# A change to a kernel

A Trainium2 kernel in raw Bass. Each change is traced through the code before it is run; then its result is given, and at the end why.

## The inputs

From the reference program:

~~~python
kernel_name = 'mk_gnn_resnorm_d2_gnn_r8_1b3ecb'
~~~

The reference program's inputs, by name, type and shape:

~~~text
x: float32 [6250, 256]
src: int32 [200000]
dst: int32 [200000]
edge_weight: float32 [200000]
node_vec: float32 [6250]
L0_gnn_gat_w: float32 [256, 256]
L0_gnn_gat_a_src: float32 [4, 64]
L0_gnn_gat_a_tgt: float32 [4, 64]
L0_gnn_gat_b: float32 [256]
L0_gnn_ln_local_g: float32 [256]
L0_gnn_ln_local_b: float32 [256]
L0_gnn_ln_global_g: float32 [256]
L0_gnn_ln_global_b: float32 [256]
L0_gnn_ln2_g: float32 [256]
L0_gnn_ln2_b: float32 [256]
L0_gnn_in_proj_w: float32 [512, 256]
L0_gnn_conv_w: float32 [256, 4]
L0_gnn_conv_b: float32 [256]
L0_gnn_x_proj_w: float32 [48, 256]
L0_gnn_dt_proj_w: float32 [256, 16]
L0_gnn_dt_proj_b: float32 [256]
L0_gnn_A_log: float32 [256, 16]
L0_gnn_D_param: float32 [256]
L0_gnn_out_proj_w: float32 [256, 256]
L0_gnn_wl: float32 [256, 256]
L0_gnn_wg: float32 [256, 256]
L0_gnn_ff1_w: float32 [512, 256]
L0_gnn_ff1_b: float32 [512]
L0_gnn_ff2_w: float32 [256, 512]
L0_gnn_ff2_b: float32 [256]
L1_gnn_W: float32 [256, 256]
L1_gnn_b: float32 [256]
L1_gnn_gamma: float32 [256]
L1_gnn_beta: float32 [256]
~~~

## The kernel

This version passes the check below. Parts that the changes do not touch are left out, as marked.

~~~python
from contextlib import ExitStack
import concourse.bass as bass
from concourse import mybir
F32 = mybir.dt.float32
BF16 = mybir.dt.bfloat16
I32 = mybir.dt.int32
ALU = mybir.AluOpType
ACT = mybir.ActivationFunctionType
AX = mybir.AxisListType
N, E, D = 6250, 200000, 256
HEADS, HD = 4, 64
TP = 125
TILES = N // TP
# ... lines 14 to 24 left out
CH = 250
# ... lines 26 to 47 left out
class Parts:
# ... lines 49 to 54 left out
    def sem(self, name):
        self.sems.append(self.nc.alloc_semaphore(self.prefix + name))
# ... lines 57 to 60 left out
def rsqrt(v, link, out, value, half, square):
    MAGIC, STEPS = float(0x5F3759DF), 3
    link(v.tensor_scalar(out.bitcast(I32), value.bitcast(I32), 1, None, ALU.logical_shift_right))
    v.tensor_scalar(half, value, -0.5, None, ALU.mult)
    link(v.tensor_scalar(out.bitcast(I32), out.bitcast(I32), -1.0, MAGIC, ALU.mult, ALU.add))
    for _ in range(STEPS):
        link(v.tensor_tensor(square, out, out, ALU.mult))
        link(v.tensor_tensor(square, square, half, ALU.mult))
        link(v.scalar_tensor_tensor(out, square, 1.5, out, ALU.add, ALU.mult))
def tables_block(nc, A, S, K):
    G = 5
    GN = G * TP
    with ExitStack() as stack:
# ... lines 74 to 99 left out
        PAIRS = TILES // G // 2
# ... lines 101 to 160 left out
            @block.scalar
            def _(act):
                act.wait_ge(vw_done, 1)
                act.wait_ge(weights_in, 48)
                act.copy(waug[:, :, D:], psw[:, :, :]).then_inc(vw_copied, 1)
                def step(i, first):
                    for par in range(2):
                        if not first:
                            act.wait_ge(rows_out[par], i * 16)
                            act.wait_ge(rows_maxed, i * 2 + par - 1)
                        for j in range(G):
                            act.wait_ge(proj_done, i * (2 * G) + par * G + j + 1)
                            act.copy(rows[:, par, j], psr[j][:, :]).then_inc(proj_copied, 1)
                step(0, True)
                with act.Fori(1, PAIRS) as i:
                    step(i, False)
            @block.vector
            def _(v):
                link = Link(v, link_v)
                v.wait_ge(const_in, 64)
                v.wait_ge(dst_in, 16)
                v.tensor_reduce(lowhigh[:, 0], dst2[:, :, :], axis=AX.X, op=ALU.min)
                link(v.tensor_reduce(lowhigh[:, 1], dst2[:, :, :], axis=AX.X, op=ALU.max))
                v.tensor_tensor(span[:, :], lowhigh[:, 1], lowhigh[:, 0], ALU.subtract).then_inc(span_ready, 1)
                v.memset(K.acc[:, :, :], 0.0)
                link(v.memset(smax5[:, :, :], NEG))
                def row_max(i, first):
                    link.restart()
                    for par in range(2):
                        v.wait_ge(proj_copied, i * (2 * G) + (par + 1) * G)
                        v.tensor_copy(K.tgt[:, bass.ds((i * 2 + par) * G, G)], rows[:, par, :, ROW:])
                        v.tensor_tensor(smax5[:, :, :], smax5[:, :, :], rows[:, par, :, D:D + HEADS], ALU.max).then_inc(rows_maxed, 1)
                        v.wait_ge(rows_maxed, i * 2 + par + 1)
                v.memset(pad[:, :], 0.0).then_inc(pad_ready, 1)
                row_max(0, True)
                with v.Fori(1, PAIRS) as i:
                    row_max(i, False)
                link.restart()
                v.tensor_reduce(smax1[:, :], smax5[:, :, :].rearrange("p g h -> p h g"), axis=AX.X, op=ALU.max).then_inc(smax_ready, 1)
                v.wait_ge(span_in, 16)
                link(v.tensor_reduce(widest[:, :], spanrow[:, :], axis=AX.X, op=ALU.max))
                link(v.tensor_scalar(reach[:, :], K.steps[:, :], widest[:, 0:1], None, ALU.is_le))
                link(v.tensor_reduce(nrounds[:, :], reach[:, :], axis=AX.X, op=ALU.add))
                link(v.tensor_copy(K.rounds[:, :], nrounds[:, :]))
        M.close()
def local_block(nc, A, S, K):
    SLOTS = 3
    HALF = KB // 2
    HC = 16
    HSTEPS = E // TP // HC
    HPER = 5
    HBLOCKS = HSTEPS // HPER
    RT = 5
    LONGEST = 1600
    LOG1P = [-0.0031760570127516985, 0.019542528316378593, -0.05637361481785774, 0.10543623566627502, -0.1526966691017151,
             0.1966327428817749, -0.24951615929603577, 0.33329710364341736, -0.49999892711639404, 1.0]
    PROJECT, GATES, SCAN, LEAVE = range(4)
    TURNS = NCH + LEAVE
    BC = 32
    WEIGHED, JOINED = 2, 2
    def order():
        def whole(s):
            for part in ("score", "weigh", "sum"):
                yield part, s, 0
        yield "prepare", 0, 0
        s = 0
        for b in range(HBLOCKS):
            h = b * HPER
            yield "score", s, 0
            yield "count", h, 0
            yield "count", h + 1, 0
            yield "weigh", s, 0
            yield "count", h + 2, 0
            yield "count", h + 3, 0
            yield "sum", s, 0
            yield "count", h + 4, 0
            s += 1
        yield "degrees", 0, 0
        yield from whole(s)
        yield "keys", 0, 0
        yield from whole(s + 1)
        yield from whole(s + 2)
        s += 3
        for t in range(0, TILES, 2):
            yield "score", s, 0
            yield "rank", t, 0
            yield "weigh", s, 0
            yield "rank", t + 1, 0
            yield "sum", s, 0
            s += 1
        yield "enter", 0, 0
        yield from whole(s)
        yield from whole(s + 1)
        s += 2
        rest = [part for q in range(s, NSB) for part in whole(q)]
        rest += [("weigh", NSB, 0), ("sum", NSB, 0), ("weigh", NSB + 1, 0), ("sum", NSB + 1, 0)]
        units = [(i, n) for i in range(TURNS) for n in range(DSTATE)]
        assert len(rest) <= len(units)
        at = 0
        for j, (i, n) in enumerate(units):
            yield "unit", i, n
            while at < (j + 1) * len(rest) // len(units):
                yield rest[at]
                at += 1
    def pieces_of(t):
        out = []
        for first, end, op in ((0, t * TP, ALU.is_le), (t * TP, N, ALU.is_lt)):
            count = -(-(end - first) // LONGEST)
            for j in range(count):
                out.append((first + (end - first) * j // count, first + (end - first) * (j + 1) // count, op))
        return out
    with ExitStack() as stack:
        M = Parts(nc, stack, "loc_")
        base = M.sb("base", [128, NSB])
        base_i = M.sb("base_i", [1, NSB], I32)
        src = M.sb("src", [EP, NSB * KB], I32)
        rel = M.sb("rel", [EP, NSB * KB])
        pen = M.sb("pen", [EP, NSB, KB], BF16)
        rows = M.sb("rows", [EP, SLOTS, KB, ROW + 1])
        sel = M.sb("sel", [EP, 4, KB, W])
        dstrow = M.sb("dstrow", [BOTH, 2, HALF * EP], I32)
        selT = M.sb("selT", [BOTH, 2, HALF * EP], BF16)
        tscore = M.sb("tscore", [BOTH, 4, 2, SPLITS, 2 * HEADS], BF16)
        pidx2 = M.sb("pidx2", [BOTH, 1])
        stack_id = M.sb("stack_id", [BOTH, W])
        part = M.sb("part", [BOTH, 2, ROW + 1])
        score = M.sb("score", [EP, KB, HEADS])
        leaky = M.sb("leaky", [EP, 4, KB, HEADS])
        expo = M.sb("expo", [EP, KB, HEADS])
        masked = M.sb("masked", [EP, 4, KB, HEADS])
        emax = M.sb("emax", [EP, 4, KB, HEADS])
        emax1 = M.sb("emax1", [EP, 1])
        emaxall = M.sb("emaxall", [TP, EP])
        degrow = M.sb("degrow", [TILES, TP])
        noise = M.sb("noise", [TILES, TP])
        keyrow = M.sb("keyrow", [TILES, TP])
        keycol = M.sb("keycol", [TP, TILES])
        tri = M.sb("tri", [TP, TP])
        total = M.sb("total", [TP, RT])
        smaller = M.sb("smaller", [TP, TILES, 8])
        with ExitStack() as early:
            H = Parts(nc, early, "loc_")
            srcs = H.sb("srcs", [TP, E // TP], I32)
            hi = H.sb("hi", [TP, E // TP], I32)
            lo = H.sb("lo", [TP, E // TP], I32)
            hi_b = H.sb("hi_b", [TP, E // TP], BF16)
            lo_b = H.sb("lo_b", [TP, E // TP], BF16)
            place = H.sb("place", [TP, LO, HC], BF16)
            ohhi = H.sb("ohhi", [TP, 2, HI, HC], BF16)
            ohlo = H.sb("ohlo", [TP, 2, LO, HC], BF16)
            far = H.sb("far", [EP, NSB * KB])
            hist = H.sb("hist", [HI, LO])
            counts = H.sb("counts", [LO, HI])
            split = H.sb("split", [TP, TILES, SPLITS, 2 * HEADS], BF16)
            limit = H.sb("limit", [TP, TILES, HEADS])
            left = H.sb("left", [TP, TILES, 2 * HEADS])
            both = H.sb("both", [TP, TILES, 2, HEADS])
            smaxall = H.sb("smaxall", [EP, TP * HEADS])
        with ExitStack() as early:
            H = Parts(nc, early, "loc_")
            keys = H.sb("keys", [TP, N])
            seen = H.sb("seen", [TP, LONGEST], BF16)
            xrows = H.sb("xrows", [TP, 2, RT, D])
        in_w = M.sb("in_w", [128, 2, 2 * D])
        x_w = M.sb("x_w", [128, 2, 128])
        dt_w = M.sb("dt_w", [DTR, D])
        out_w = M.sb("out_w", [128, 2, D])
        conv_w = M.sb("conv_w", [128, 2, DCONV])
        conv_b = M.sb("conv_b", [128, 2, 1])
        dt_b = M.sb("dt_b", [128, 2, 1])
        d_par = M.sb("d_par", [128, 2, 1])
# ... lines 332 to 347 left out
        mag = M.sb("mag", [128, 2, CH])
        pos = M.sb("pos", [128, 2, CH])
        series = M.sb("series", [128, 2, CH])
# ... lines 351 to 390 left out
        dt_done, dt_left, mag_ready, poly_ready, dt_ready, dtx_ready = sems(
            "dt_done", "dt_left", "mag_ready", "poly_ready", "dt_ready", "dtx_ready")
# ... lines 393 to 409 left out
        def stages(i):
            return (lambda lag: 0 <= i - lag < NCH), i - PROJECT, i - GATES, i - SCAN, i - LEAVE
        with nc.Block() as block:
            @block.sync
            def _(sp):
# ... lines 415 to 457 left out
                    sp.dma_start(degrow[:, :], S.deg[0:N].rearrange("(t p) -> t p", p=TP)).then_inc(key_parts_in, 16)
                def key_rows():
                    sp.wait_ge(key_ready, 1)
                    sp.dma_start(S.key.rearrange("(t p) -> t p", p=TP), keyrow[:, :]).then_inc(key_out, 16)
                    x_tiles(0)
                    x_tiles(1)
                    sp.wait_ge(key_out, 16)
                    sp.dma_start(keys[:, :], S.key.partition_broadcast(TP)).then_inc(keys_in, 16)
                def enter():
                    sp.wait_ge(pad_ready, 1)
                    sp.dma_start(xr[:, :, :], rows_of(S.xs, 0)).then_inc(x_in, 16)
                    for t, a in ((in_w, A.in_wT), (out_w, A.out_wT)):
                        sp.dma_start(t[:, :, :], a.rearrange("(k p) n -> p k n", p=128)).then_inc(params_in, 16)
                    x_cols = A.x_wT.rearrange("(k p) n -> p k n", p=128)
                    sp.dma_start(x_w[:, :, 0:DTR], x_cols[:, :, 0:DTR]).then_inc(params_in, 16)
                    for at in (32, 64, 96):
                        sp.dma_start(x_w[:, :, at:at + BC], x_cols[:, :, DTR:DTR + BC]).then_inc(params_in, 16)
                    sp.dma_start(dt_w[:, :], A.dt_wT).then_inc(params_in, 16)
                    for t, a in ((conv_w, A.conv_w), (conv_b, A.conv_b), (dt_b, A.dt_b), (d_par, A.d_param), (a_log, A.a_log)):
                        sp.dma_start(t[:, :, :], a).then_inc(params_in, 16)
                def unit(i, n):
                    on, a, b, c, e = stages(i)
                    if n == 2 and on(PROJECT) and a + 1 < NCH:
                        sp.wait_ge(x_turned, a + 1)
                        sp.dma_start(xr[:, :, :], rows_of(S.xs, a + 1)).then_inc(x_in, 16)
                    if n == 13 and on(LEAVE):
                        sp.wait_ge(out_copied, e + 1)
                        sp.dma_start(rows_of(S.ys, e), yrows[:, :, :]).then_inc(stored, 16)
                def body():
                    for what, j, n in order():
                        if what == "prepare":
                            prepare()
                        elif what == "score" and j + 3 < NSB:
                            dst_rows(j + 3)
                            target_rows(j + 3)
                        elif what == "degrees":
                            degrees()
                        elif what == "keys":
                            key_rows()
                        elif what == "rank" and j % RT == RT - 1 and j // RT + 2 < TILES // RT:
                            sp.wait_ge(scattered, 16 * (j + 1))
                            x_tiles(j // RT + 2)
                        elif what == "enter":
                            enter()
                        elif what == "unit":
                            unit(j, n)
                    sp.wait_ge(stored, 16 * NCH)
                    sp.wait_ge(arrived, 3)
                    sp.sem_inc(go["pool"], 1)
                    sp.wait_ge(pool_left, 1)
                    for sem in (*round_sems, arrived, pool_left):
                        sp.sem_clear(sem)
                    for name in go:
                        sp.sem_inc(go[name], 1)
                rounds(sp, body)
                sp.wait_ge(emax_ready, 1)
                sp.dma_start(S.emax.rearrange("(p a) -> p a", a=1), emax1[:, :]).then_inc(emax_out, 16)
                sp.wait_ge(emax_out, 16)
                sp.dma_start(emaxall[:, :], S.emax.partition_broadcast(TP)).then_inc(emax_in, 16)
            @block.gpsimd
            def _(pool):
                pool.wait_ge(setup_in, 64)
                def gather(s):
                    if s >= SLOTS:
                        pool.wait_ge(summed, s - SLOTS + 1)
                    for k in range(KB):
                        pool.indirect_dma_start(rows[:, s % SLOTS, k, 0:ROW], None, S.proj,
                                                bass.IndirectOffsetOnAxis(ap=src[:, s * KB + k:s * KB + k + 1], axis=0)
                                                ).then_inc(rows_in[s % SLOTS], 16)
                def scatter(q):
                    pool.wait_ge(rank_ready, q + 1)
                    pool.wait_ge(xrows_in[q % 2], 16 * (q // 2 + 1))
                    for t in range(q * RT, (q + 1) * RT):
                        pool.indirect_dma_start(S.xs, bass.IndirectOffsetOnAxis(ap=K.rank[:, t:t + 1], axis=0),
                                                xrows[:, q % 2, t % RT, :], None).then_inc(scattered, 16)
                def unit(i, n):
                    on, a, b, c, e = stages(i)
                    slot = 1 - i % 2
                    if on(GATES) and n == 1:
                        pool.wait_ge(tanh_ready, b + 1)
                        if b >= 2:
                            pool.wait_ge(y_ready, b - 1)
                        pool.tensor_tensor(xc[:, slot], tanh[:, :, :], conv[:, :, :], ALU.mult).then_inc(xc_ready, 1)
                    if on(GATES) and n == 13:
                        pool.wait_ge(poly_ready, b + 1)
                        if b >= 2:
                            pool.wait_ge(decay_ready, (b - 1) * DSTATE)
                            pool.wait_ge(bx_ready, (b - 1) * DSTATE)
                        pool.tensor_tensor(dt[:, slot], series[:, :, :], pos[:, :, :], ALU.add).then_inc(dt_ready, 1)
                        pool.wait_ge(dt_ready, b + 1)
                        pool.tensor_tensor(dtx[:, slot], dt[:, slot], xc[:, slot], ALU.mult).then_inc(dtx_ready, 1)
                    if on(GATES) and n == 15:
                        pool.wait_ge(z_copied, b + 1)
                        if b >= 2:
                            pool.wait_ge(y_ready, b - 1)
                        pool.tensor_tensor(zs[:, slot], tz[:, :, :], z[:, :, :], ALU.mult).then_inc(zs_ready, 1)
                def body():
                    for what, j, n in order():
                        if what == "prepare":
                            gather(0)
                            gather(1)
                        elif what == "score" and j + 2 < NSB:
                            gather(j + 2)
                        elif what == "rank" and j % RT == RT - 1:
                            scatter(j // RT)
                        elif what == "unit":
                            unit(j, n)
                    pool.wait_ge(zs_ready, NCH)
                    pool.wait_ge(go["pool"], 1)
                    for slot in range(SLOTS):
                        pool.wait_ge(rows_in[slot], 16 * KB * len(range(slot, NSB, SLOTS)))
                    pool.wait_ge(scattered, 16 * TILES)
                    pool.dma_reset()
                    for sem in queued:
                        pool.sem_clear(sem)
                    pool.sem_inc(pool_left, 1)
                    pool.wait_ge(go["pool"], 2)
                    pool.sem_clear(go["pool"])
                rounds(pool, body)
            @block.tensor
            def _(pe):
                def exchange(s):
                    if s >= 0:
                        pe.wait_ge(scored, min(s + 1, NSB))
                    if s >= 3:
                        pe.wait_ge(added, s - 2)
                    if 0 <= s - JOINED:
                        b = s - JOINED
                        pe.wait_ge(copied, b + 1)
                        for half in range(2):
                            last = nc.tensor.matmul(psT[:, half * W:(half + 1) * W], part[:, b % 2, half * 128:(half + 1) * 128],
                                                    stack_id[:, :], start=True, stop=True)
                        last = nc.tensor.matmul(psT[0:HEADS + 1, 2 * W:3 * W], part[:, b % 2, D:], stack_id[:, :], start=True, stop=True)
                    if s + 1 < NSB:
                        b = s + 1
                        pe.wait_ge(sel_ready, b + 1)
                        pe.wait_ge(tscore_in[b % 4], 32 * (b // 4 + 1))
                        for k in range(HALF):
                            for c in range(SPLITS):
                                last = nc.tensor.matmul(psX[:, k * 4 * HEADS:(k + 1) * 4 * HEADS], selT[:, b % 2, k * EP:(k + 1) * EP],
                                                        tscore[:, b % 4, :, c], start=(c == 0), stop=(c == SPLITS - 1))
                    last.then_inc(x_done, 1)
                def sums(s):
                    pe.wait_ge(weighed, s + 1)
                    if s >= 1:
                        pe.wait_ge(copied, s)
                    for k in range(KB):
                        lane = psA[0:W, 0:ROW + 1] if k % 2 == 0 else psA[LANE:BOTH, 0:ROW + 1]
                        last = nc.tensor.matmul(lane, sel[:, s % 4, k], rows[:, s % SLOTS, k], start=(k < 2), stop=(k >= KB - 2))
                    last.then_inc(summed, 1)
                def count(step):
                    pe.wait_ge(oh_ready, step + 1)
                    for c in range(HC):
                        last = nc.tensor.matmul(psh, ohlo[:, step % 2, :, c], ohhi[:, step % 2, :, c],
                                                start=(step == 0 and c == 0), stop=(step == HSTEPS - 1 and c == HC - 1))
                    last.then_inc(oh_used, 1)
                def degrees():
                    pe.wait_ge(counted, 1)
                    nc.tensor.transpose(psP[0:HI, 0:LO], counts[:, :], K.ident[:, :]).then_inc(counts_turned, 1)
                def key_columns():
                    pe.wait_ge(key_ready, 1)
                    pe.wait_ge(hist_ready, 1)
                    nc.tensor.transpose(psP[0:TP, 0:TILES], keyrow[:, :], K.ident[0:TILES, 0:TILES]).then_inc(col_done, 1)
                def spread_b(c, n, slot):
                    if c * DSTATE + n >= 2:
                        pe.wait_ge(scanned, c * DSTATE + n - 1)
                    nc.tensor.matmul(drive[n % 2], pick[:, n:n + 1].to_broadcast([128, 128]),
                                     parts[:, slot].unsqueeze(1).to_broadcast([128, 2, CH]), start=True, stop=True).then_inc(b_done, 1)
# ... lines 626 to 635 left out
                def unit(i, n):
# ... lines 637 to 668 left out
                    if n == 6 and on(GATES):
# ... lines 670 to 677 left out
                    if n == 8 and on(GATES):
# ... lines 679 to 682 left out
                    if n == 10 and on(LEAVE):
                        if on(GATES):
# ... lines 685 to 694 left out
                    if n in (12, 13) and on(GATES):
# ... lines 696 to 704 left out
                    if n == DSTATE - 1 and on(GATES):
# ... lines 706 to 728 left out
            def _(act):
# ... lines 730 to 745 left out
                def key_columns():
                    act.wait_ge(col_done, 1)
                    act.copy(keycol[:, :], psP[0:TP, 0:TILES]).then_inc(col_copied, 1)
                def body():
                    link = Link(act, link_a)
                    def unit(i, n):
# ... lines 752 to 764 left out
                        if on(GATES) and n == 0:
# ... lines 766 to 779 left out
                        if on(GATES) and n == 7:
# ... lines 781 to 783 left out
                        if on(GATES) and n == 8:
                            act.wait_ge(rest1_ready, b + 1)
                            act.copy(parts[64:128, 1 - u], rest[64:128, :]).then_inc(part2_ready, 1)
                        if on(GATES) and n == 9:
# ... lines 788 to 790 left out
                            for half in range(2):
                                last = act.activation(mag[:, half], proj[:, half], ACT.Abs, bias=dt_b[:, half])
# ... lines 793 to 795 left out
                            act.activation(mag[:, :, :], mag[:, :, :], ACT.Exp, scale=-1.0).then_inc(dt_left, 1)
                            act.wait_ge(dt_left, b + 1)
                            act.activation(series[:, :, :], mag[:, :, :], ACT.Copy, scale=LOG1P[0]).then_inc(mag_ready, 1)
                        if on(GATES) and n == 10:
# ... lines 800 to 806 left out
                        if on(GATES) and n == 14:
# ... lines 808 to 833 left out
            def _(v):
# ... lines 835 to 851 left out
                def body():
                    link = Link(v, link_v)
                    def prepare():
# ... lines 855 to 857 left out
                        link(v.tensor_tensor(limit[:, :, :], K.tgt[:, :, :], K.smax[0:TP, :].unsqueeze(1).to_broadcast([TP, TILES, HEADS]), ALU.add))
                        link(v.scalar_tensor_tensor(limit[:, :, :], limit[:, :, :], 0.2, limit[:, :, :], ALU.mult, ALU.max))
# ... lines 860 to 870 left out
                        v.tensor_scalar(far[:, :], rel[:, :], 0.0, NEG / 4, ALU.is_lt, ALU.mult)
                        link(v.tensor_scalar(pen[:, :, :], spread(rel[:, :]), float(W - 1), NEG / 4, ALU.is_gt, ALU.mult))
# ... lines 873 to 889 left out
                    def scores(s):
# ... lines 891 to 895 left out
                        link(v.scalar_tensor_tensor(leaky[:, b], score[:, :, :], 0.2, score[:, :, :], ALU.mult, ALU.max))
# ... lines 897 to 901 left out
                    def weigh(s):
                        v.wait_ge(w_ready, s + 1)
                        there = rows[:, s % SLOTS, :, 0:D].rearrange("p k (h f) -> p k h f", h=HEADS)
                        v.tensor_tensor(there, there, psw[:, :, :].unsqueeze(3).to_broadcast([EP, KB, HEADS, HD]), ALU.mult).then_inc(weighed, 1)
# ... lines 906 to 915 left out
                        v.tensor_tensor(ohhi[:, step % 2], hi_b[:, cols].unsqueeze(1).to_broadcast([TP, HI, HC]), place[:, 0:HI], ALU.is_equal)
                        v.tensor_tensor(ohlo[:, step % 2], lo_b[:, cols].unsqueeze(1).to_broadcast([TP, LO, HC]), place[:, :, :], ALU.is_equal
                                        ).then_inc(oh_ready, 1)
                    def key_rows():
                        v.wait_ge(key_parts_in, 16)
                        v.tensor_tensor(keyrow[:, :], degrow[:, :], noise[:, :], ALU.add).then_inc(key_ready, 1)
                        link(v.memset(smaller[:, :, :], 0.0))
                    def rank(t):
                        if t == 0:
                            v.wait_ge(col_copied, 1)
                            v.wait_ge(keys_in, 16)
                        key = keycol[:, t:t + 1]
                        for j, (a, b, op) in enumerate(pieces_of(t)):
                            link(v.tensor_scalar(seen[:, 0:b - a], keys[:, a:b], key, 0.0, op, ALU.add, accum_out=smaller[:, t, j:j + 1]))
                        link(v.scalar_tensor_tensor(seen[:, 0:TP], keys[:, t * TP:(t + 1) * TP], key, tri[:, :], ALU.is_equal, ALU.mult,
                                                    accum_out=smaller[:, t, 7:8]))
                        if t % RT == RT - 1:
                            link(v.tensor_reduce(total[:, :], smaller[:, t - RT + 1:t + 1], axis=AX.X, op=ALU.add))
                            v.tensor_copy(K.rank[:, t - RT + 1:t + 1], total[:, :]).then_inc(rank_ready, 1)
                    def enter():
                        v.wait_ge(scattered, 16 * TILES)
                        v.memset(x_w[:, :, :], 0.0).then_inc(pad_ready, 1)
                        v.memset(state[:, :, :], 0.0)
                        v.memset(xin[:, :, 0:DCONV - 1], 0.0)
                        link(v.tensor_tensor(rest[:, 0:BC], K.ident[:, 32:64], K.ident[:, 64:96], ALU.add))
                        v.tensor_tensor(pick[:, :], rest[:, 0:BC], K.ident[:, 96:128], ALU.add)
                        v.wait_ge(params_in, 16 * 12)
                        v.tensor_scalar(conv_w[:, :, :], conv_w[:, :, :], 0.5, None, ALU.mult)
                        v.tensor_scalar(conv_b[:, :, :], conv_b[:, :, :], 0.5, None, ALU.mult)
                        v.wait_ge(a_ready, 1)
                        v.tensor_scalar(a_neg[:, :, :], a_neg[:, :, :], -1.0, None, ALU.mult).then_inc(init_ready, 1)
                        v.wait_ge(init_ready, 1)
                    def push(c, n, slot):
                        v.wait_ge(b_done, c * DSTATE + n + 1)
                        v.tensor_tensor(drive[n % 2], drive[n % 2], dtx[:, slot], ALU.mult).then_inc(bx_ready, 1)
                    def unit(i, n):
                        on, a, b, c, e = stages(i)
                        u = i % 2
                        at = c * DSTATE + n + 1
                        if on(SCAN):
                            if n == 0:
                                v.wait_ge(dtx_ready, c + 1)
                                push(c, 0, u)
                            v.wait_ge(bx_ready, at)
                            v.wait_ge(decay_ready, at)
                            if at >= 3:
                                v.wait_ge(hc_ready, at - 2)
                            for half in range(2):
                                last = v.tensor_tensor_scan(h[:, n % 2, half], decay[:, n % 2, half], drive[n % 2][:, half],
                                                            state[:, half, n:n + 1], ALU.mult, ALU.add)
                            last.then_inc(scanned, 1)
                            if n + 1 < DSTATE:
                                push(c, n + 1, u)
                        if n == 0 and on(LEAVE):
                            v.wait_ge(y_summed, (e + 1) * DSTATE)
                            v.wait_ge(zs_ready, e + 1)
                            if e >= 1:
                                v.wait_ge(out_done, e)
                            for half in range(2):
                                last = v.scalar_tensor_tensor(y[:, half], xc[:, 1 - u, half], d_par[:, half], sumY[:, half], ALU.mult, ALU.add)
                            last.then_inc(y_left, 1)
                            v.wait_ge(y_left, e + 1)
                            v.tensor_tensor(y[:, :, :], y[:, :, :], zs[:, 1 - u], ALU.mult).then_inc(y_ready, 1)
                        if n == 4 and on(PROJECT):
                            v.wait_ge(main_copied, a + 1)
                            if on(GATES):
                                v.wait_ge(xc_ready, b + 1)
                            for half in range(2):
                                last = v.tensor_scalar(conv[:, half], xin[:, half, 3:], conv_w[:, half, 3:4], conv_b[:, half], ALU.mult, ALU.add)
                            link(last)
                            for k in range(DCONV - 1):
                                for half in range(2):
                                    last = v.scalar_tensor_tensor(conv[:, half], xin[:, half, k:k + CH], conv_w[:, half, k:k + 1],
                                                                  conv[:, half], ALU.mult, ALU.add)
                                if k < DCONV - 2:
                                    link(last)
                            last.then_inc(conv_ready, 1)
                        if n == 7 and on(GATES):
                            v.wait_ge(part1_ready, b + 1)
                            v.tensor_tensor(rest[64:128, :], proj[64:128, 0], parts[64:128, 1 - u], ALU.subtract).then_inc(rest1_ready, 1)
                        if n == 9 and on(GATES):
                            v.wait_ge(part2_ready, b + 1)
                            v.tensor_tensor(rest[96:128, :], rest[96:128, :], parts[96:128, 1 - u], ALU.subtract).then_inc(rest2_ready, 1)
                        if n in (11, 12) and on(GATES):
                            if n == 11:
                                v.wait_ge(mag_ready, b + 1)
                            for q in ((1, 2, 3, 4) if n == 11 else (5, 6, 7, 8, 9)):
                                last = v.scalar_tensor_tensor(series[:, :, :], series[:, :, :], LOG1P[q], mag[:, :, :], ALU.add, ALU.mult)
                                if q < 9:
                                    link(last)
                            if n == 12:
                                last.then_inc(poly_ready, 1)
                        if on(SCAN):
                            v.wait_ge(scanned, at)
                            v.wait_ge(c_done, at)
                            if at >= 3:
                                v.wait_ge(y_summed, at - 2)
                            v.tensor_tensor(hc[:, n % 2], h[:, n % 2], psC[:, 0:CH].unsqueeze(1).to_broadcast([128, 2, CH]), ALU.mult
                                            ).then_inc(hc_ready, 1)
                    for what, j, n in order():
                        if what == "prepare":
                            prepare()
                        elif what == "score":
                            scores(j)
                            if j + 2 < NSB:
                                select(j + 2)
                        elif what == "weigh" and j < NSB:
                            weigh(j)
                        elif what == "sum" and j >= JOINED:
                            add_sums(j - JOINED)
                        elif what == "count":
                            count(j)
                        elif what == "keys":
                            key_rows()
                        elif what == "rank":
                            rank(j)
                        elif what == "enter":
                            enter()
                        elif what == "unit":
                            unit(j, n)
                    link(v.tensor_scalar(base[:, :], base[:, :], float(W), float(N), ALU.add, ALU.min))
                    v.tensor_scalar(rel[:, :], rel[:, :], float(W), None, ALU.subtract)
                    link(v.tensor_copy(base_i[:, :], base[0:1, :]))
                    leave(v, "dve")
                rounds(v, body)
                v.tensor_reduce(emax1[:, :], emax[:, :, :, :].rearrange("p q k h -> p (q k h)"), axis=AX.X, op=ALU.max).then_inc(emax_ready, 1)
                v.wait_ge(emax_in, 16)
                setup(v.tensor_reduce(K.emax[:, :], emaxall[:, :], axis=AX.X, op=ALU.max))
        M.close()
def gcn_pass(nc, A, S, K):
    SLOTS = 5
    with ExitStack() as stack:
        M = Parts(nc, stack, "gcn_")
        base = M.sb("base", [128, NSB])
        base_i = M.sb("base_i", [1, NSB], I32)
        src = M.sb("src", [EP, NSB * KB], I32)
        rel = M.sb("rel", [EP, NSB * KB])
        rows = M.sb("rows", [EP, SLOTS, KB, D])
        sel = M.sb("sel", [EP, 4, KB, W])
        stack_id = M.sb("stack_id", [BOTH, W])
        part = M.sb("part", [BOTH, 2, D])
        psA = [M.ps(f"psA{i}", [BOTH, 512]) for i in range(2)]
        psT = [M.ps(f"psT{i}", [128, 512]) for i in range(2)]
        rows_in = [M.sem(f"rows_in{i}") for i in range(SLOTS)]
        sel_ready, summed, copied, turned, added, link_v = (M.sem(n) for n in ("sel_ready", "summed", "copied", "turned", "added", "link_v"))
        queued = rows_in
        round_sems = [sem for sem in M.sems if sem not in queued]
        setup_in, arrived, pool_left, link_s = (M.sem(n) for n in ("setup_in", "arrived", "pool_left", "link_s"))
        go = {e: M.sem(f"go_{e}") for e in ("pe", "act", "pool", "dve")}
        def rounds(eng, body):
            turns = eng.value_load(K.rounds[0:1, 0:1], min_val=1, max_val=-(-N // W))
            with eng.Fori(0, turns):
                body()
        def leave(eng, name):
            eng.sem_inc(arrived, 1)
            eng.wait_ge(go[name], 1)
            eng.sem_clear(go[name])
        with nc.Block() as block:
            @block.sync
            def _(sp):
                sp.dma_start(src[:, :], A.src_cols).then_inc(setup_in, 16)
                sp.dma_start(rel[:, :].bitcast(I32), A.dst_cols).then_inc(setup_in, 16)
                def body():
                    sp.wait_ge(arrived, 3)
                    sp.sem_inc(go["pool"], 1)
                    sp.wait_ge(pool_left, 1)
                    for sem in (*round_sems, arrived, pool_left):
                        sp.sem_clear(sem)
                    for name in go:
                        sp.sem_inc(go[name], 1)
                rounds(sp, body)
            @block.gpsimd
            def _(pool):
                pool.wait_ge(setup_in, 32)
                def body():
# ... lines 1091 to 1183 left out
def nodes_block(nc, A, S, K):
    G = 2
    GN = G * TP
    GROUPS = N // GN
    ENTER, MIX, FEED, LEAVE = range(4)
    TURNS = GROUPS + LEAVE
    assert TURNS % 4 == 0
    with ExitStack() as stack:
# ... lines 1192 to 1200 left out
        rank = M.sb("rank", [TP, 2, G], I32)
# ... lines 1202 to 1258 left out
        with nc.Block() as block:
# ... lines 1260 to 1288 left out
            def _(pool):
                def turn(i, u, on):
                    if on(ENTER):
                        if later(i, 2):
                            hold(pool, rows_used, i - 1)
                        pool.tensor_copy(rank[:, u % 2], K.rank[:, bass.ds(i * G, G)]).then_inc(rank_ready, 1)
                        hold(pool, rank_ready, i + 1)
                        for j in range(G):
                            pool.indirect_dma_start(ym[:, u % 2, j, :], None, S.ys,
                                                    bass.IndirectOffsetOnAxis(ap=rank[:, u % 2, j:j + 1], axis=0)).then_inc(ym_in[u % 2], 16)
# ... lines 1299 to 1406 left out
            def _(v):
# ... lines 1408 to 1422 left out
                def centre(at, out, t):
                    for j in range(G):
                        last = v.tensor_scalar(out[:, j], t[:, j], mv[:, at, j, 0:1], rstd[:, at, j:j + 1], ALU.subtract, ALU.mult)
                    link.note(last)
                def turn(i, u, on):
# ... lines 1428 to 1445 left out
                    if on(ENTER):
# ... lines 1447 to 1449 left out
                        v.scalar_tensor_tensor(den[:, :, :], eps_e[:, :, :], 1e-16, psR[:, :, D:D + HEADS], ALU.mult, ALU.add)
# ... lines 1451 to 1459 left out
                    if on(ENTER):
# ... lines 1461 to 1463 left out
                        v.tensor_tensor(hag, hag, vec(LG_G), ALU.mult)
                        link.need()
                        v.tensor_tensor(pre[:, :, :].rearrange("p j (h f) -> p j h f", h=HEADS),
                                        psR[:, :, 0:D].rearrange("p j (h f) -> p j h f", h=HEADS),
                                        den[:, :, :].unsqueeze(3).to_broadcast([TP, G, HEADS, HD]), ALU.mult).then_inc(rows_used, 1)
                    if on(FEED):
                        link.need()
                        link.note(v.tensor_tensor(f[:, :, :], f[:, :, :], vec(L2_G), ALU.mult))
# ... lines 1472 to 1478 left out
                    if on(MIX):
# ... lines 1480 to 1484 left out
                        link(v.scalar_tensor_tensor(h[:, mix], gate[:, :, :], 1.0, h[:, mix], ALU.add, ALU.mult))
                        v.scalar_tensor_tensor(h[:, mix], h[:, mix], 0.5, ha[:, mix], ALU.mult, ALU.add).then_inc(h_ready, 1)
# ... lines 1487 to 1504 left out
                    if on(ENTER):
                        link.need()
                        link(v.tensor_tensor(hlg, hlg, vec(LL_G), ALU.mult))
                        v.tensor_tensor(hlg, hlg, vec(LL_B), ALU.add).then_inc(normed, 1)
                    if on(FEED):
                        link.need()
                        for j in range(G):
                            last = v.tensor_scalar(x1d[:, feed, j], x1[:, feed, j], dinv[:, (u - FEED) % 4, j:j + 1], None, ALU.mult)
# ... lines 1513 to 1515 left out
def output_block(nc, A, S, K, out):
# ... lines 1517 to 1522 left out
    with ExitStack() as stack:
# ... lines 1524 to 1557 left out
        with nc.Block() as block:
# ... lines 1559 to 1625 left out
            def _(v):
# ... lines 1627 to 1633 left out
                def scale(c, slot):
                    v.wait_ge(o_done, c + 1)
                    v.tensor_tensor(o[:, :, bass.ds(c * CN, CN)], psO[:, slot, :, 0:CN],
                                    dinv[:, bass.ds(c * CN, CN)].unsqueeze(1).to_broadcast([128, 2, CN]), ALU.mult).then_inc(scaled, 1)
# ... lines 1638 to 1646 left out
                link(v.tensor_tensor(gain[:, :], gain[:, :], vec[:, 1], ALU.mult))
                link(v.tensor_tensor(shift[:, :], mv[:, :, 0], gain[:, :], ALU.mult))
                v.tensor_tensor(shift[:, :], vec[:, 2], shift[:, :], ALU.subtract).then_inc(norm_ready, 1)
                link.restart()
                def last_norm(q, slot):
# ... lines 1652 to 1669 left out
                    for t in range(GT):
                        last = v.tensor_scalar(y[:, slot, t], y[:, slot, t], mv1[:, t, 0:1], rstd1[:, t:t + 1], ALU.subtract, ALU.mult)
# ... lines 1672 to 1679 left out
def build(nc, A, out):
    S, K = Named(), Named()
    S.proj = nc.dram_tensor("proj_rows", (N, ROW), F32).ap()
    S.stgt = nc.dram_tensor("target_scores", (NA, SPLITS * 2 * HEADS), BF16).ap()
    S.bound = nc.dram_tensor("score_bounds", (N, HEADS), F32).ap()
    S.smax = nc.dram_tensor("source_maxima", (TP * HEADS,), F32).ap()
    S.low = nc.dram_tensor("window_lows", (NSB,), F32).ap()
    S.span = nc.dram_tensor("superblock_widths", (NSB,), F32).ap()
    S.deg = nc.dram_tensor("out_degrees", (NHIST,), F32).ap()
    S.key = nc.dram_tensor("keys", (N,), F32).ap()
    S.rank = nc.dram_tensor("ranks", (N,), I32).ap()
    S.xs = nc.dram_tensor("ordered_rows", (N, D), F32).ap()
    S.ys = nc.dram_tensor("mamba_rows", (N, D), F32).ap()
    S.x1 = nc.dram_tensor("x1_rows", (N, D), F32).ap()
    S.x1d = nc.dram_tensor("x1_scaled_rows", (N, D), F32).ap()
    S.dinv = nc.dram_tensor("degree_scales", (N,), F32).ap()
    S.emax = nc.dram_tensor("score_maxima", (EP,), F32).ap()
    with ExitStack() as stack:
# ... lines 1698 to 1705 left out
        K.rank = P.sb("rank", [TP, TILES], I32)
        K.tgt = P.sb("tgt", [TP, TILES, HEADS])
# ... lines 1708 to 1761 left out
~~~

## The check

Each version is built for the chip and then run in the instruction-level simulator with its race detector on. The run must end, and the outputs must be finite and agree with the reference within bounds. A version can fail by a data race, a semaphore race, a deadlock, NaN or inf, wrong values, a read of memory that it has not written, or a refusal by the build. The simulator fills memory that was never written with NaN and refuses most reads of bytes that still belong to an earlier tile.

## Change 1, to the kernel above

~~~diff
--- before.py
+++ after.py
@@ -538,8 +538,13 @@
                         if b >= 2:
                             pool.wait_ge(y_ready, b - 1)
                         pool.tensor_tensor(xc[:, slot], tanh[:, :, :], conv[:, :, :], ALU.mult).then_inc(xc_ready, 1)
+                    if on(GATES) and n == 11:
+                        pool.wait_ge(mag_ready, b + 1)
+                        for q in range(1, 10):
+                            pool.scalar_tensor_tensor(series[:, :, :], series[:, :, :], LOG1P[q], mag[:, :, :], ALU.add, ALU.mult
+                                                      ).then_inc(poly_ready, 1)
+                            pool.wait_ge(poly_ready, b * 9 + q)
                     if on(GATES) and n == 13:
-                        pool.wait_ge(poly_ready, b + 1)
                         if b >= 2:
                             pool.wait_ge(decay_ready, (b - 1) * DSTATE)
                             pool.wait_ge(bx_ready, (b - 1) * DSTATE)
@@ -996,15 +1001,6 @@
                         if n == 9 and on(GATES):
                             v.wait_ge(part2_ready, b + 1)
                             v.tensor_tensor(rest[96:128, :], rest[96:128, :], parts[96:128, 1 - u], ALU.subtract).then_inc(rest2_ready, 1)
-                        if n in (11, 12) and on(GATES):
-                            if n == 11:
-                                v.wait_ge(mag_ready, b + 1)
-                            for q in ((1, 2, 3, 4) if n == 11 else (5, 6, 7, 8, 9)):
-                                last = v.scalar_tensor_tensor(series[:, :, :], series[:, :, :], LOG1P[q], mag[:, :, :], ALU.add, ALU.mult)
-                                if q < 9:
-                                    link(last)
-                            if n == 12:
-                                last.then_inc(poly_ready, 1)
                         if on(SCAN):
                             v.wait_ge(scanned, at)
                             v.wait_ge(c_done, at)
~~~

### Trace

1. Diff, hunk by hunk.
- Hunk 1, gpsimd `unit`: adds a block at `n == 11 and on(GATES)`. It waits on `mag_ready`, then issues nine `pool.scalar_tensor_tensor` on `series` and `mag` (SBUF, [128, 2, CH], F32). Each increments `poly_ready` and is waited on.
- Same hunk: drops `pool.wait_ge(poly_ready, b + 1)` at `n == 13`.
- Hunk 2, vector `unit`: removes the `n in (11, 12)` block, which held the `mag_ready` wait, nine operations, eight `link` calls and one `poly_ready` increment.

2. Arithmetic. The removed block ran q = 1..4 at n = 11 and 5..9 at n = 12, each doing `series = (series + LOG1P[q]) * mag`. The new loop `range(1, 10)` runs q = 1..9 with the same operators and operand order. The seed is still ACT's `series = mag * LOG1P[0]`. LOG1P has ten entries, indices 0 to 9, and is defined in `local_block`, which encloses the pool closure. The values are therefore unchanged.

3. Counts of `poly_ready`. NCH = 6250/250 = 25.
- b = 0: the waits are 1..9.
- b = 1: the count starts at 9 and the waits are 10..18.
- b = 24: it starts at 216 and the waits are 217..225.
Each wait needs exactly the increments issued so far, all from this one queue. After q = 9 the queue has waited for b*9+9, so `dt = series + pos` at n = 13 reads a finished `series`. That closes the dropped wait. It also satisfies the Trainium skill's GPSIMD page, where consecutive Pool instructions do not form a barrier: every one of the nine is waited on.

4. Does the pool see ACT's `series` and `mag`? The block opens with `pool.wait_ge(mag_ready, b + 1)`. ACT increments `mag_ready` on the Copy that writes `series`, after waiting `dt_left >= b + 1` for the Exp that writes `mag`. For b = 0 the wait is 1, for b = 24 it is 25. Both read-after-write edges hold.

5. `pos`, read at n = 13, formerly came through DVE. Its writer is in a left-out part. At i = 1 (b = 0), SCAN is off, so DVE's waits in `unit` before the old increment were `part2_ready` and `mag_ready`, besides older ones. Those come from ACT units up to n = 9, and `mag_ready` is the latest of them. The direct pool wait on `mag_ready` inherits the same ACT history. For later b the same code writes `pos` at the same place, so nothing is lost.

6. `xc[:, slot]`, read by `dtx` at n = 13, is written by the pool at n = 1 without an own `xc_ready` wait. Formerly DVE passed `xc_ready` along. Does the new path? `mag` comes from `proj`, produced by the PE from projections of `xc`; those PE lines are left out. Also, each core serves the same 16 partitions in both instructions, and the order comes from the pool's `mag_ready` wait, which data flow places after the `xc` projection. DVE's own `v.wait_ge(part2_ready, b + 1)` rests on that chain too. No new hole appears.

7. Write-after-read at the next chunk: ACT rewrites `mag` at n = 9 of i + 1 with Abs, and `series` with Copy. The guard sits in left-out lines 788 to 795. Suspicion: what if it is a wait `poly_ready >= b`, now met after one ninth of the work? Take b = 1, i = 2: such a wait would pass at count 1. But the pool also read `series` in the `dt` add, so the old code needed a guard ordered after `dt_ready`, which follows all nine steps on the pool. In addition, `decay` for chunk c = b - 1 is consumed by DVE with `v.wait_ge(decay_ready, at)` during the same i, and depends on `dt` of that chunk. A guard that protected `series` from the pool's read protects `mag` as well. The exact line is not printed, so a small doubt stays.

8. Deadlock? The pool at (i, 11) now waits for ACT at (i, 9). Formerly it waited at (i, 13) for DVE at (i, 12), which waited for the same ACT signal. Gathers falling between n = 11 and n = 13 now come behind the poly wait. Do ACT or PE need such a gather to reach n = 9? `gather(j + 2)` belongs to a "score" entry and feeds superblock j + 2, whose `sums` come later in `order()`. So (i, 9) needs no entry after (i, 11). DVE's `v.wait_ge(xc_ready, b + 1)` at n = 4 looks to pool n = 1, which is earlier. At n = 0 of the next i it needs `dtx_ready >= c + 1`, from pool n = 13, which no longer needs DVE n = 12. There is no cycle.

9. Round end. The pool passes `zs_ready >= NCH` and then `go["pool"]`. `sp` clears `round_sems` after `pool_left`. `poly_ready` has its last increment and wait well before that, so the clear is ordered; the next round starts at 0.

10. Neighbours of the removed DVE block. Before it is `rest[96:128]` with `rest2_ready`; after it is `v.wait_ge(scanned, at)`. `hc` reads `h` under `scanned` and `psC` under `c_done`, not under a link. The next `push` uses `b_done` and `dtx_ready`, the scan waits `bx_ready`, and `y` uses `y_left`. The eight links are gone together, increment and wait alike; `conv` forms its own links afterwards.

11. Legality of the operands on the new engine. `series` and `mag` are made with `M.sb`, so GpSimd touches no PSUM. The scalar is an immediate, there are two tensor inputs, and the output lies exactly on the first input, as on DVE. Is the instruction itself accepted on Pool? The Trainium skill lists elementwise work as possible though slower, but does not name this instruction for GPSIMD. The printed pool code uses only `tensor_tensor` and `tensor_copy`. This remains the main risk for the build. Contention for the shared port pair costs time, not correctness.

12. Weighing. Values, counts, ordering and the clear all hold. The riskiest new access is the pool's in-place `series` update, closed by `pool.wait_ge(mag_ready, b + 1)` before it and `pool.wait_ge(poly_ready, b * 9 + q)` after each step. Residual doubts are a build refusal of the Pool form first, then the unseen ACT guard. The forecast is a pass.

Verdict before the run: it passes the check (chance of passing: 77 in 100).

### Result

The version was refused by the build.

~~~text
ValueError: I-6098: Engine Pool is invalid for TensorScalarPtr instruction. Must be DVE. A scalar_tensor_tensor runs only on the Vector engine (DVE), and the compiler refuses the program. Use nc.vector.scalar_tensor_tensor
  line 581, in _: rounds(pool, body)
  line 405, in rounds: body()
  line 569, in body: unit(j, n)
  line 544, in unit: pool.scalar_tensor_tensor(series[:, :, :], series[:, :, :], LOG1P[q], mag[:, :, :], ALU.add, ALU.mult
~~~

## Trying a fix

Step 11 already found this: `scalar_tensor_tensor` at line 544, in `unit`, is new on Pool, and I-6098 says its TensorScalarPtr form must be DVE. A repair splits each step into an add and a multiply; a separate `poly_step` keeps `poly_ready` at one increment per chunk.

~~~diff
--- before.py
+++ after.py
@@ -389,6 +389,6 @@
         dbc_done, part1_ready, rest1_ready, part2_ready, rest2_ready, parts_ready = sems(
             "dbc_done", "part1_ready", "rest1_ready", "part2_ready", "rest2_ready", "parts_ready")
-        dt_done, dt_left, mag_ready, poly_ready, dt_ready, dtx_ready = sems(
-            "dt_done", "dt_left", "mag_ready", "poly_ready", "dt_ready", "dtx_ready")
+        dt_done, dt_left, mag_ready, poly_step, poly_ready, dt_ready, dtx_ready = sems(
+            "dt_done", "dt_left", "mag_ready", "poly_step", "poly_ready", "dt_ready", "dtx_ready")
         decay_ready, b_done, c_done, bx_ready, scanned, hc_ready, y_summed = sems(
             "decay_ready", "b_done", "c_done", "bx_ready", "scanned", "hc_ready", "y_summed")
@@ -542,8 +542,13 @@
                         pool.wait_ge(mag_ready, b + 1)
                         for q in range(1, 10):
-                            pool.scalar_tensor_tensor(series[:, :, :], series[:, :, :], LOG1P[q], mag[:, :, :], ALU.add, ALU.mult
-                                                      ).then_inc(poly_ready, 1)
-                            pool.wait_ge(poly_ready, b * 9 + q)
+                            pool.tensor_scalar(series[:, :, :], series[:, :, :], LOG1P[q], None, ALU.add).then_inc(poly_step, 1)
+                            pool.wait_ge(poly_step, b * 17 + 2 * q - 1)
+                            last = pool.tensor_tensor(series[:, :, :], series[:, :, :], mag[:, :, :], ALU.mult)
+                            if q < 9:
+                                last.then_inc(poly_step, 1)
+                                pool.wait_ge(poly_step, b * 17 + 2 * q)
+                        last.then_inc(poly_ready, 1)
                     if on(GATES) and n == 13:
+                        pool.wait_ge(poly_ready, b + 1)
                         if b >= 2:
                             pool.wait_ge(decay_ready, (b - 1) * DSTATE)
~~~

The refused form is gone, and all nine steps stay on Pool. `poly_step` rises by 17 per chunk, to 425, and each wait names the count just reached; `poly_ready` reaches `b + 1`, as any unseen guard likely expects. Risks are a refusal of Pool `tensor_scalar`, a left-out `round_sems` that misses the new semaphore, and unseen ordering that ran through DVE. A pass is more likely than not. Chance of passing: 77 in 100.

The patched version passed the check.

Step 11 had raised the question of the refusal, not found the answer; the message gave it. The run confirms that Pool takes `tensor_scalar` with an immediate and that 17 `poly_step` increments per chunk pass the check; it was not run on a chip. That `poly_step` is cleared between rounds rests on the left-out definitions of `sems` and `round_sems`, and the printed result does not show whether a second round ran. The patch cures the fault and keeps the polynomial on Pool, at the price of 18 instructions for nine and one more semaphore. Keeping `poly_ready` at one increment per chunk serves a guess at left-out guards, and no run tested that need alone.

## Why change 1 failed

The rule comes from the message: a `scalar_tensor_tensor` is accepted only on the Vector engine, and the build refuses it on any Pool stream, whatever its operand memory, shapes, counts and waits. Before the change the nine steps were called on `v`, as every other printed call of that form still is. The separate `tensor_scalar` add and `tensor_tensor` multiply do not fall under the refusal on Pool.

On a chip. The build refuses this version, so no program exists and nothing reaches a chip.

The trace in hindsight. The forecast in step 12, a pass at 77, was wrong. Step 11 asked the deciding question, "Is the instruction itself accepted on Pool?", and named it the main risk for the build, but left it open. Step 11 also checked the SBUF operand pair and the immediate, but these do not decide whether Pool accepts the instruction. The printed code gave a hint, though not the rule: every `scalar_tensor_tensor` was called on `v` before the change, while the pool's printed compute was only `tensor_tensor` and `tensor_copy`. The hint was no list of what Pool accepts either, since the patched version passed with `tensor_scalar` there.

Step 6 notes that "each core serves the same 16 partitions in both instructions". That agrees with the Trainium skill's GPSIMD page, whose hazard is a read of partitions that a different core wrote. The order it names, the wait chain through `mag_ready`, is only partly printed.

Steps 2 and 3 recount correctly: nine steps, waits 217 to 225 in the last chunk. Step 7's doubt about a guard on `poly_ready` stays open for the nine increments per chunk of change 1, because the patched version gives that semaphore one per chunk. Its pass shows that the polynomial can run on Pool with the printed waits, not that the counts of change 1 would have passed.

To carry over. When a change moves an instruction from the Vector engine to GpSimd, check that the builder accepts that exact instruction on the new engine before checking waits; `scalar_tensor_tensor` is refused on Pool even with SBUF operands and an immediate scalar.
